# A change to a kernel

A Trainium2 kernel in raw Bass. Each change is traced through the code before it is run; then its result is given, and at the end why.

## The kernel

This version passes the check below. Lines that stand in the diff are not repeated here, as marked.

~~~python
from contextlib import ExitStack
import concourse.bass as bass
from concourse import mybir
F32 = mybir.dt.float32
F32R = mybir.dt.float32r
U32 = mybir.dt.uint32
ALU = mybir.AluOpType
ACT = mybir.ActivationFunctionType
AX_X = mybir.AxisListType.X
P = 128
EULER = 2.718281828459045
EPS_TOPK = 1e-08
EPS_NORM = 1e-08
def build(nc, x, cond, gate_w, gate_b, time_w, time_b, ew1, eb1, ew2, eb2, sw1, sb1, sw2, sb2, mod_w, out):
    B, L, D = x.shape
    E = gate_w.shape[1]
    H = sw1.shape[1]
    R = L // D
    RH = R // 2
    DC = D // P
    IC = D // P
    HC = H // P
    HALF = RH * D
    SLOTS = 2
    SEG = 3
    HEAD = L // 3
    WRIST = 2 * (L // 3)
    NOT_WRIST, NOT_HEAD = 1, 2
    GROUPS = 2 * B
    COEF = SLOTS * SEG + SEG * E
    AGG = 3
    assert HALF == 512 and B == 2 and E == 4 and DC == 2 and R == 4
    STEPS = GROUPS * (1 + SLOTS)
# ... lines 34 to 40 stand in the diff
        ends = [[0, -(-(HEAD - r) // R), -(-(WRIST - r) // R), D] for r in range(half * RH, half * RH + RH)]
        runs = []
        for s in range(SEG):
            spans = [(e[s], e[s + 1]) for e in ends]
            if len(set(spans)) == 1:
                runs.append((s, 0, RH, *spans[0]))
            else:
                runs += [(s, n, 1, *span) for n, span in enumerate(spans)]
        return runs
    with ExitStack() as ctx:
        def sb(name, shape, dt=F32):
            return ctx.enter_context(nc.sbuf_tensor(name, shape, dt))
        def sem(name):
            return ctx.enter_context(nc.semaphore(name))
        x_raw = sb("x_raw", [P, B, 2, IC, HALF])
        acc = sb("acc", [P, DC, GROUPS * HALF])
        x_hi = sb("x_hi", [P, DC, GROUPS * HALF], F32R)
        x_lo = sb("x_lo", [P, DC, GROUPS * HALF], F32R)
        gelu = sb("gelu", [P, G_RING, HALF])
        h_hi = sb("h_hi", [P, H_RING, HALF], F32R)
        h_lo = sb("h_lo", [P, H_RING, HALF], F32R)
        w1_raw = sb("w1_raw", [P, DC, H])
        w2_raw = sb("w2_raw", [P, HC, D])
        w1_hi = sb("w1_hi", [P, 2, DC, HC, P], F32R)
        w1_lo = sb("w1_lo", [P, 2, DC, HC, P], F32R)
        w2_hi = sb("w2_hi", [P, 2, HC, D], F32R)
        w2_lo = sb("w2_lo", [P, 2, HC, D], F32R)
# ... lines 68 to 76 stand in the diff
        time_b_sb = sb("time_b_sb", [B, 2 * E])
        cond_col = sb("cond_col", [P, DC, B])
        silu_t = sb("silu_t", [P, DC, B])
        silu_e = sb("silu_e", [P, DC, B])
        silu = sb("silu", [P, DC, B])
        base_e = sb("base_e", [P, E])
        lg = sb("lg", [B, 3 * E])
        lt = sb("lt", [B, 8, E])
        prob = sb("prob", [B, 8])
        top = sb("top", [B, 8])
        top_i = sb("top_i", [B, 8], U32)
        rt = sb("rt", [B, 8, SLOTS])
        ident2 = sb("ident2", [B, B])
        iota_e = sb("iota_e", [B, E])
        seg_mask = sb("seg_mask", [B, 2, E])
        coef_row = sb("coef_row", [B, COEF])
        coef_diag = sb("coef_diag", [B, B, COEF])
        coef = sb("coef", [P, B, COEF])
        bias_t = sb("bias_t", [P, B, SEG, E])
        bias_s = sb("bias_s", [P, DC, B, SEG])
        bias = sb("bias", [P, DC, B, SEG])
        mod_raw = sb("mod_raw", [P, DC, D])
        mod_y = sb("mod_y", [P, IC, B])
        mod_t = sb("mod_t", [P, B, IC, D])
        mod_hi = sb("mod_hi", [P, B, IC, D], F32R)
        mod_lo = sb("mod_lo", [P, B, IC, D], F32R)
        mod_sq = sb("mod_sq", [P, B, IC, D])
        norm_sq = sb("norm_sq", [P, B * DC])
        minus_half = sb("minus_half", [P, B * DC])
        minus_one = sb("minus_one", [B, 1])
        norm = sb("norm", [P, B * DC])
        rows = sb("rows", [P, IC, HALF])
        rows_hi = sb("rows_hi", [P, IC, HALF], F32R)
        rows_lo = sb("rows_lo", [P, IC, HALF], F32R)
        y = sb("y", [P, DC, HALF])
        ident = sb("ident", [P, P])
        ones = sb("ones", [P, P])
        hid = [ctx.enter_context(nc.psum_tensor(f"hid{n}", [P, HALF], F32)) for n in range(HID_RING)]
        mlp = [ctx.enter_context(nc.psum_tensor(f"mlp{n}", [P, HALF], F32)) for n in range(DC)]
        extra = [ctx.enter_context(nc.psum_tensor(f"extra{n}", [P, HALF], F32)) for n in range(2)]
        x_landed = [sem(f"x_landed{g}") for g in range(GROUPS)]
        w1_landed = sem("w1_landed")
        w2_landed = sem("w2_landed")
        b1_landed = [sem(f"b1_landed{n}") for n in range(LOADS)]
        cond_landed = sem("cond_landed")
        router_landed = sem("router_landed")
        b2_landed = sem("b2_landed")
        mod_landed = sem("mod_landed")
        pool_step = sem("pool_step")
        dve_step = sem("dve_step")
        consts_ready = sem("consts_ready")
        silu_exp_ready = sem("silu_exp_ready")
        silu_ready = sem("silu_ready")
        sw_hi_ready = sem("sw_hi_ready")
# ... lines 131 to 148 stand in the diff
        diag_ready = sem("diag_ready")
        mod_ready = sem("mod_ready")
        norm_sq_ready = sem("norm_sq_ready")
        norm_ready = sem("norm_ready")
        rows_copied = sem("rows_copied")
        rows_ready = sem("rows_ready")
        y_ready = sem("y_ready")
        stored = sem("stored")
        block = ctx.enter_context(nc.Block())
# ... lines 158 to 165 stand in the diff
        def span(g, dc=None):
            return slice(g * HALF, (g + 1) * HALF)
        w1_src = [sw1.rearrange("(c p) h -> p c h", p=P), ew1.rearrange("e (c p) h -> e p c h", p=P)]
        w2_src = [sw2.rearrange("(p j) d -> p j d", j=HC), ew2.rearrange("e (p j) d -> e p j d", j=HC)]
        b1_src = [sb1.rearrange("(p j) -> p j", j=HC), eb1.rearrange("e (p j) -> e p j", j=HC)]
        x_src = x.rearrange("b (c p f r) d -> b f p c (r d)", p=P, f=2, r=RH)
        out_dst = out.rearrange("b (c p f r) d -> b f p c (r d)", p=P, f=2, r=RH)
        @block.sync
        def _(sp):
# ... lines 175 to 191 stand in the diff
            for g in range(GROUPS):
                for oc in range(DC):
                    sp.wait_ge(y_ready, DC * g + oc + 1)
                    sp.dma_start(out_dst[g // 2, g % 2][:, oc], y[:, oc]).then_inc(stored, 16)
            sp.wait_ge(stored, 16 * DC * GROUPS)
        @block.gpsimd
        def _(pool):
            chain = [0]
            def link(ins):
                chain[0] += 1
# ... lines 202 to 224 stand in the diff
            g.memset(seg_mask[:, 0, NOT_HEAD:NOT_HEAD + 1], 0.0)
            g.memset(seg_mask[:, 1, NOT_WRIST:NOT_WRIST + 1], 0.0)
            g.memset(prob[:], -1.0).then_inc(consts_ready, 1)
            pool.wait_ge(consts_ready, 1)
            pool.wait_ge(cond_landed, 16 * B)
            link(g.tensor_scalar(silu_t[:], cond_col[:], -1.0, None, ALU.mult))
# ... lines 231 to 238 stand in the diff
            link(g.tensor_scalar(lt[:, 3], lt[:, 1], 1.0, None, ALU.add))
            link(g.tensor_tensor(lt[:, 4], lt[:, 0], lt[:, 3], ALU.mult))
            link(g.tensor_tensor(lt[:, 4], lt[:, 4], lt[:, 2], ALU.add))
            link(g.tensor_scalar(rt[:, 0, 0:1], lt[:, 4, 0:1], lt[:, 4, 1:2], lt[:, 4, 2:3], ALU.max, ALU.max))
            link(g.tensor_scalar(rt[:, 0, 0:1], rt[:, 0, 0:1], lt[:, 4, 3:4], None, ALU.max))
            link(g.tensor_scalar(lt[:, 5], lt[:, 4], rt[:, 0, 0:1], None, ALU.subtract))
            link(g.tensor_tensor(lt[:, 6], base_e[0:B, :], lt[:, 5], ALU.pow))
            link(g.tensor_tensor(rt[:, 7], lt[:, 6, 0:2], lt[:, 6, 2:4], ALU.add))
            link(g.tensor_tensor(rt[:, 0, 1:2], rt[:, 7, 0:1], rt[:, 7, 1:2], ALU.add))
            link(g.tensor_tensor(rt[:, 0, 0:1], rt[:, 0, 1:2], minus_one[:, 0:1], ALU.pow))
            g.tensor_scalar(prob[:, 0:E], lt[:, 6], rt[:, 0, 0:1], None, ALU.mult).then_inc(prob_ready, 1)
            pool.wait_ge(top_ready, 1)
            link(g.tensor_tensor(rt[:, 1, 0:1], top[:, 0:1], top[:, 1:2], ALU.add))
            link(g.tensor_scalar(rt[:, 1, 0:1], rt[:, 1, 0:1], EPS_TOPK, None, ALU.add))
            link(g.tensor_tensor(rt[:, 1, 1:2], rt[:, 1, 0:1], minus_one[:, 0:1], ALU.pow))
            link(g.tensor_scalar(rt[:, 2], top[:, 0:SLOTS], rt[:, 1, 1:2], None, ALU.mult))
            link(g.tensor_copy(rt[:, 3], top_i[:, 0:SLOTS]))
            link(g.tensor_scalar(rt[:, 4], rt[:, 3], float(NOT_HEAD), -1.0, ALU.is_equal, ALU.mult))
            link(g.tensor_scalar(rt[:, 5], rt[:, 3], float(NOT_WRIST), -1.0, ALU.is_equal, ALU.mult))
            link(g.tensor_scalar(rt[:, 4:6], rt[:, 4:6], 1.0, None, ALU.add))
            by_slot = coef_row[:, 0:SLOTS * SEG].rearrange("b (s g) -> b s g", g=SEG)
            by_expert = coef_row[:, SLOTS * SEG:].rearrange("b (g e) -> b g e", e=E)
            g.tensor_tensor(by_slot[:, :, 0], rt[:, 2], rt[:, 4], ALU.mult)
            g.tensor_tensor(by_slot[:, :, 1], rt[:, 2], rt[:, 5], ALU.mult)
            g.tensor_copy(by_slot[:, :, 2], rt[:, 2])
            for s in range(SLOTS):
                link(g.tensor_scalar(lt[:, s], iota_e[:], rt[:, 3, s:s + 1], rt[:, 2, s:s + 1],
                                     ALU.is_equal, ALU.mult))
            link(g.tensor_tensor(by_expert[:, 2], lt[:, 0], lt[:, 1], ALU.add))
            link(g.tensor_tensor(by_expert[:, 0], by_expert[:, 2], seg_mask[:, 0], ALU.mult))
            link(g.tensor_tensor(by_expert[:, 1], by_expert[:, 2], seg_mask[:, 1], ALU.mult))
            for b in range(B):
                last = g.tensor_scalar(coef_diag[:, b], coef_row[:], ident2[:, b:b + 1], None, ALU.mult)
            last.then_inc(diag_ready, 1)
            for n in range(1, LOADS):
                if n == 2:
# ... lines 275 to 281 stand in the diff
                for c in range(DC):
                    link(g.tensor_copy(w1_hi[:, u, c], src[:, c]))
                    g.tensor_tensor(w1_lo[:, u, c], src[:, c], w1_hi[:, u, c].bitcast(F32), ALU.subtract).then_inc(w1_ready, 1)
                pool.wait_ge(w2_landed, 16 * (n + 1))
                if n in LAST_STEP_OF_BUFFER:
                    pool.wait_ge(h_used, HC * LAST_STEP_OF_BUFFER[n])
                for c in range(2):
                    js = slice(c * HC // 2, (c + 1) * HC // 2)
                    link(g.tensor_copy(w2_hi[:, u, js], w2_raw[:, js]))
# ... lines 291 to 323 stand in the diff
                nc.scalar.activation(w2_hi[:, 0, js], w2_raw[:, js], ACT.Copy).then_inc(sw_hi_ready, 1)
            def extras(names):
                for name in names:
                    if name[0] == "x":
                        copy_x(int(name[1]))
                    elif name[0] == "T":
                        copy_rows(name)
            for t in range(STEPS):
                load = UNITS[t // 2][0]
                for j in range(HC):
                    n = HC * t + j
                    act.wait_ge(hidden_ready, n + 1)
                    if n >= G_RING:
                        act.wait_ge(h_ready, n - G_RING + 1)
                    if j == 0:
                        act.wait_ge(b1_landed[load], 16)
                    nc.scalar.activation(gelu[:, n % G_RING], hid[n % HID_RING][:], ACT.Gelu_apprx_tanh,
                                         bias=b1[:, load, j:j + 1]).then_inc(gelu_ready, 1)
                    extras(hooks(t, j))
            extras(TAIL)
        @block.vector
        def _(dve):
            chain = [0]
            def link(ins):
                chain[0] += 1
# ... lines 349 to 368 stand in the diff
                        if load == 0:
                            last = v.scalar_tensor_tensor(out=to, in0=of, scalar=bias[:, c, b, s:s + 1], in1=to,
                                                          op0=ALU.add, op1=ALU.add)
                        else:
# ... lines 373 to 388 stand in the diff
                        dve.wait_ge(coef_ready, 1)
                        dve.wait_ge(b2_landed, 16 * (1 + E))
                        for c in range(DC):
                            link(v.tensor_tensor(bias_t[:], coef[:, :, SLOTS * SEG:].rearrange("p b (g e) -> p b g e", e=E),
                                                 eb2_col[:, c, :].unsqueeze(1).unsqueeze(1).to_broadcast([P, B, SEG, E]), ALU.mult))
                            link(v.tensor_reduce(bias_s[:, c], bias_t[:], AX_X, ALU.add))
                            v.tensor_scalar(bias[:, c], bias_s[:, c], sb2_col[:, c:c + 1], None, ALU.add).then_inc(bias_ready, 1)
                    elif name == "modT":
                        dve.wait_ge(cond_landed, 16 * B)
                        link(v.tensor_scalar(mod_y[:], cond_col[:], float(D) ** -0.5, None, ALU.mult))
                        for b in range(B):
                            for c in range(IC):
                                v.tensor_scalar(mod_t[:, b, c], extra[0][:, c * D:(c + 1) * D], mod_y[:, c, b:b + 1],
                                                None, ALU.mult).then_inc(mod_scaled, 1)
                        dve.wait_ge(mod_scaled, B * IC)
                        v.tensor_tensor(mod_sq[:], mod_t[:], mod_t[:], ALU.mult).then_inc(mod_ready, 1)
                        v.tensor_copy(mod_hi[:], mod_t[:]).then_inc(mod_ready, 1)
                        dve.wait_ge(mod_ready, 2)
                        v.tensor_tensor(mod_lo[:], mod_t[:], mod_hi[:], ALU.subtract).then_inc(mod_ready, 1)
                    elif name == "normsq":
                        v.tensor_scalar(norm_sq[:], extra[0][:, 0:B * DC], EPS_NORM, None, ALU.add).then_inc(norm_sq_ready, 1)
                    elif name[0] == "T":
                        f = 2 * int(name[1]) + int(name[2])
                        for c in range(IC):
                            dve.wait_ge(rows_copied, IC * f + c + 1)
                            link(v.tensor_copy(rows_hi[:, c], rows[:, c]))
                            v.tensor_tensor(rows_lo[:, c], rows[:, c], rows_hi[:, c], ALU.subtract).then_inc(rows_ready, 1)
                    elif name[0] == "M":
# ... lines 417 to 441 stand in the diff
                    extras(["coef"])
                if t > 0:
                    add_step(t - 1)
                for j in range(HC):
                    n = HC * t + j
                    if n >= H_RING:
                        dve.wait_ge(h_used, n - H_RING + 1)
                    dve.wait_ge(gelu_ready, n + 1)
                    v.tensor_copy(h_hi[:, n % H_RING], gelu[:, n % G_RING]).then_inc(h_hi_ready, 1)
                    dve.wait_ge(h_hi_ready, n + 1)
# ... lines 452 to 457 stand in the diff
                        chain[0] += 1
                        dve.wait_ge(dve_step, chain[0])
                        v.max_index(top_i[:], top[:], prob[:]).then_inc(top_ready, 1)
            add_step(STEPS - 1)
# ... lines 462 to 473 stand in the diff
                if k == 0:
                    return
                was = USES[k - 1]
                if was[0] == "x":
                    pe.wait_ge(x_copied, DC * (int(was[1]) + 1))
                elif was[0] == "T":
                    pe.wait_ge(rows_copied, IC * (2 * int(was[1]) + int(was[2]) + 1))
                elif was[0] == "M":
                    pe.wait_ge(y_ready, DC * (2 * int(was[1]) + int(was[2]) + 1))
# ... lines 483 to 492 stand in the diff
                        pe.wait_ge(x_landed[grp], 16)
                        for c in range(DC):
                            for r in range(RH):
                                for i in range(IC):
# ... lines 497 to 523 stand in the diff
                    elif name == "coef":
                        pe.wait_ge(diag_ready, 1)
                        last = nc.tensor.matmul(extra[0][:, 0:B * COEF], ones[0:B, :],
                                                coef_diag[:].rearrange("b c k -> b (c k)"), start=True, stop=True)
                    elif name == "modT":
                        pe.wait_ge(mod_landed, 16)
                        for i in range(IC):
                            for o in range(DC):
                                k = i * D + o * P
                                last = nc.tensor.transpose(extra[0][:, k:k + P], mod_raw[:, o, i * P:(i + 1) * P], ident[:])
                    elif name == "normsq":
                        pe.wait_ge(mod_ready, 1)
                        for b in range(B):
                            for o in range(DC):
                                k = b * DC + o
                                for i in range(IC):
                                    last = nc.tensor.matmul(extra[0][:, k:k + 1], mod_sq[:, b, i, o * P:(o + 1) * P],
# ... lines 541 to 563 stand in the diff
                grp = 2 * b + t % 2
                u = load % 2
# ... lines 566 to 604 stand in the diff
        'L0_cond_sw2', 'L0_cond_sb2', 'L1_cond_weight']
_OUTS = [((2, 1024, 256), 'float32')]
def kernel(**inputs):
    import numpy as _np
    import concourse.bacc as _bacc
    from concourse import mybir as _mybir
    from concourse.bass_utils import run_bass_kernel_spmd as _run
    nc = _bacc.Bacc("TRN2", target_bir_lowering=False, num_devices=1)
    arrays, args = {}, []
    for name in _INS:
        a = _np.ascontiguousarray(inputs[name])
        arrays[f"in_{name}_dram"] = a
        args.append(nc.dram_tensor(f"in_{name}_dram", a.shape, _mybir.dt.from_np(a.dtype), kind="ExternalInput").ap())
    for i, (shape, dtype) in enumerate(_OUTS):
        dt = _mybir.dt.from_np(_np.dtype(dtype))
        args.append(nc.dram_tensor(f"out_{i}_dram", shape, dt, kind="ExternalOutput").ap())
    build(nc, *args)
    r = _run(nc, [arrays], core_ids=[0])
    return r.results[0]["out_0_dram"]
~~~

## The check

Each version is built for the chip and then run in the instruction-level simulator with its race detector on. The run must end, and the outputs must be finite and agree with the reference within bounds. A version can fail by a data race, a semaphore race, a deadlock, NaN or inf, wrong values, a read of memory that it has not written, or a refusal by the build. The simulator fills memory that was never written with NaN and refuses most reads of bytes that still belong to an earlier tile.

## Change 1, to the kernel above

~~~diff
--- before.py
+++ after.py
@@ -34,7 +34,7 @@
     LOADS = 1 + B * SLOTS
     H_RING, HID_RING, G_RING = 4, 4, 3
     LAG = 3
-    USES = ["x0", "x1", "agg", "logits", "coef", "x2", "x3", "modT", "normsq",
+    USES = ["x0", "x1", "x2", "x3", "logits", "coef", "modT", "normsq",
             "T00", "M00", "T01", "M01", "T10", "M10", "T11", "M11"]
     USE = {name: n for n, name in enumerate(USES)}
     def segments(half):
@@ -68,9 +68,11 @@
         b1 = sb("b1", [P, LOADS, HC])
         eb2_col = sb("eb2_col", [P, DC, E])
         sb2_col = sb("sb2_col", [P, DC])
-        agg_w = sb("agg_w", [P, R, IC, AGG])
-        agg_t = sb("agg_t", [P, R, IC])
-        gate_in = sb("gate_in", [P, AGG, DC, B])
+        RUNS = 3
+        run_sum = sb("run_sum", [P, SEG, DC, B, RUNS])
+        seg_sum = sb("seg_sum", [P, SEG, DC, B])
+        avg_w = sb("avg_w", [P, AGG, DC, E])
+        seg_w = sb("seg_w", [P, SEG, DC, E])
         gate_w_sb = sb("gate_w_sb", [P, AGG, DC, E])
         time_w_sb = sb("time_w_sb", [P, DC, 2 * E])
         gate_b_sb = sb("gate_b_sb", [B, E])
@@ -131,18 +133,24 @@
         w1_ready = sem("w1_ready")
         w2_ready = sem("w2_ready")
         x_copied = sem("x_copied")
-        x_ready = sem("x_ready")
+        x_ready = [sem(f"x_ready{g}") for g in range(GROUPS)]
+        sw1_landed = [sem(f"sw1_landed{c}") for c in range(DC)]
+        ident_ready = sem("ident_ready")
+        seg_w_ready = sem("seg_w_ready")
+        seg_sum_ready = sem("seg_sum_ready")
+        rows_in_psum = sem("rows_in_psum")
+        conv_ready = sem("conv_ready")
         hidden_ready = sem("hidden_ready")
         gelu_ready = sem("gelu_ready")
         h_hi_ready = sem("h_hi_ready")
         h_ready = sem("h_ready")
+        step_ready = sem("step_ready")
         h_used = sem("h_used")
         acc_ready = sem("acc_ready")
         extra_ready = sem("extra_ready")
         coef_ready = sem("coef_ready")
         bias_ready = sem("bias_ready")
         mod_scaled = sem("mod_scaled")
-        gate_in_ready = sem("gate_in_ready")
         logits_ready = sem("logits_ready")
         prob_ready = sem("prob_ready")
         top_ready = sem("top_ready")
@@ -158,8 +166,8 @@
         UNITS = [(0, 0), (0, 1)] + [(1 + b * SLOTS + s, b) for b in range(B) for s in range(SLOTS)]
         LAST_STEP_OF_BUFFER = {2: 4, 3: 6, 4: 8}
         def hooks(t, j):
-            return {(0, 1): ["x1"], (0, 3): ["agg"], (0, 5): ["logits"], (1, 0): ["coef"], (1, 5): ["x2"],
-                    (2, 4): ["x3"], (3, 2): ["modT"], (3, 6): ["normsq"],
+            return {(0, 0): ["x1"], (0, 1): ["x2", "sum0"], (0, 2): ["x3", "sum1"], (0, 3): ["sum2"],
+                    (0, 4): ["sum3"], (0, 5): ["logits"], (1, 0): ["coef"], (3, 2): ["modT"], (3, 6): ["normsq"],
                     (7, 2): ["T00"], (7, 6): ["M00"], (8, 2): ["T01"], (8, 6): ["M01"],
                     (11, 2): ["T10"], (11, 6): ["M10"]}.get((t, j), [])
         TAIL = ["T11", "M11"]
@@ -175,17 +183,29 @@
             def load_x(g):
                 sp.dma_start(x_raw[:, g // 2, g % 2], x_src[g // 2, g % 2]).then_inc(x_landed[g], 16)
             load_x(0)
-            sp.dma_start(w1_raw[:], w1_src[0]).then_inc(w1_landed, 16)
+            for c in range(DC):
+                sp.dma_start(w1_raw[:, c], w1_src[0][:, c]).then_inc(sw1_landed[c], 16)
+            sp.dma_start(b1[:, 0, :], b1_src[0]).then_inc(b1_landed[0], 16)
             sp.dma_start(w2_raw[:], w2_src[0]).then_inc(w2_landed, 16)
             for g in range(1, GROUPS):
                 load_x(g)
+            with nc.allow_non_contiguous_dma(reason="a few hundred numbers, onto partitions"):
+                for b in range(B):
+                    sp.dma_start(cond_col[:, :, b], cond[b].rearrange("(c p) -> p c", p=P)).then_inc(cond_landed, 16)
+                sp.dma_start(gate_w_sb[:], gate_w.rearrange("(a c p) e -> p a c e", a=AGG, p=P)).then_inc(router_landed, 16)
+                sp.dma_start(time_w_sb[:], time_w.rearrange("(c p) e -> p c e", p=P)).then_inc(router_landed, 16)
+                sp.dma_start(gate_b_sb[:], gate_b.rearrange("(a e) -> a e", a=1).to_broadcast([B, E])).then_inc(router_landed, 16)
+                sp.dma_start(time_b_sb[:], time_b.rearrange("(a e) -> a e", a=1).to_broadcast([B, 2 * E])).then_inc(router_landed, 16)
+                sp.dma_start(sb2_col[:], sb2.rearrange("(c p) -> p c", p=P)).then_inc(b2_landed, 16)
+                for e in range(E):
+                    sp.dma_start(eb2_col[:, :, e], eb2[e].rearrange("(c p) -> p c", p=P)).then_inc(b2_landed, 16)
             sp.dma_start(mod_raw[:], mod_w[0, :, :, 0].rearrange("(c p) i -> p c i", p=P)).then_inc(mod_landed, 16)
             sp.wait_ge(top_ready, 1)
             for n in range(1, LOADS):
                 b, s = (n - 1) // SLOTS, (n - 1) % SLOTS
                 e = sp.value_load(top_i[b:b + 1, s:s + 1], min_val=0, max_val=E - 1)
                 sp.dma_start(b1[:, n, :], b1_src[1][bass.ds(e, 1)].rearrange("e p j -> p (e j)")).then_inc(b1_landed[n], 16)
-                sp.wait_ge(w1_ready, 2 * n)
+                sp.wait_ge(w1_ready, 2 * DC + 2 * (n - 1))
                 sp.dma_start(w1_raw[:], w1_src[1][bass.ds(e, 1)].rearrange("e p c h -> p (e c) h")).then_inc(w1_landed, 16)
                 sp.wait_ge(w2_ready, 2 * n)
                 sp.dma_start(w2_raw[:], w2_src[1][bass.ds(e, 1)].rearrange("e p j d -> p (e j) d")).then_inc(w2_landed, 16)
@@ -202,23 +222,16 @@
                 ins.then_inc(pool_step, 1)
                 pool.wait_ge(pool_step, chain[0])
             g = nc.gpsimd
+            link(g.memset(ident[:], 0.0))
+            g.affine_select(out=ident[:], in_=ident[:], compare_op=ALU.not_equal, fill=1.0, base=0,
+                            pattern=[[-1, P]], channel_multiplier=1).then_inc(ident_ready, 1)
+            pool.wait_ge(ident_ready, 1)
             g.memset(ones[:], 1.0)
-            link(g.memset(ident[:], 0.0))
-            link(g.affine_select(out=ident[:], in_=ident[:], compare_op=ALU.not_equal, fill=1.0, base=0,
-                                 pattern=[[-1, P]], channel_multiplier=1))
             g.tensor_copy(ident2[:], ident[0:B, 0:B])
             g.memset(base_e[:], EULER)
             g.memset(minus_half[:], -0.5)
             g.memset(minus_one[:], -1.0)
-            token = dict(pattern=[[1, R], [P * R, IC]], channel_multiplier=R)
-            link(g.memset(agg_w[:, :, :, 0], 1.0 / L))
-            link(g.memset(agg_w[:, :, :, 1], 1.0 / (L - (WRIST - HEAD))))
-            link(g.affine_select(out=agg_t[:], in_=agg_w[:, :, :, 1], compare_op=ALU.is_ge, fill=0.0,
-                                 base=-WRIST, **token))
-            link(g.affine_select(out=agg_w[:, :, :, 2], in_=agg_w[:, :, :, 1], compare_op=ALU.is_ge, fill=0.0,
-                                 base=-HEAD, **token))
-            link(g.tensor_tensor(agg_w[:, :, :, 1], agg_w[:, :, :, 1], agg_w[:, :, :, 2], ALU.subtract))
-            link(g.tensor_tensor(agg_w[:, :, :, 1], agg_w[:, :, :, 1], agg_t[:], ALU.add))
+            g.memset(run_sum[:], 0.0)
             for e in range(E):
                 g.memset(iota_e[:, e:e + 1], float(e))
             link(g.memset(seg_mask[:], 1.0))
@@ -231,8 +244,19 @@
             flat = "p c b -> p (c b)"
             g.tensor_tensor(silu_e[:].rearrange(flat), base_e[:, 0:DC * B], silu_t[:].rearrange(flat),
                             ALU.pow).then_inc(silu_exp_ready, 1)
+            pool.wait_ge(router_landed, 64)
+            for a, tokens in enumerate((L, L - (WRIST - HEAD), L - HEAD)):
+                last = g.tensor_scalar(avg_w[:, a], gate_w_sb[:, a], 1.0 / tokens, None, ALU.mult)
+            link(last)
+            link(g.tensor_tensor(seg_w[:, 0], avg_w[:, 0], avg_w[:, 1], ALU.add))
+            g.tensor_tensor(seg_w[:, 1], avg_w[:, 0], avg_w[:, 2], ALU.add)
+            g.tensor_tensor(seg_w[:, 2], seg_w[:, 0], avg_w[:, 2], ALU.add).then_inc(seg_w_ready, 1)
+            for grp in range(1, GROUPS):
+                pool.wait_ge(x_copied, DC * (grp + 1))
+                for c in range(DC):
+                    g.tensor_tensor(x_lo[:, c, span(grp)], acc[:, c, span(grp)], x_hi[:, c, span(grp)],
+                                    ALU.subtract).then_inc(x_ready[grp], 1)
             pool.wait_ge(logits_ready, 1)
-            pool.wait_ge(router_landed, 64)
             link(g.tensor_tensor(lt[:, 0], lg[:, 0:E], gate_b_sb[:], ALU.add))
             link(g.tensor_tensor(lt[:, 1:3], lg[:, E:3 * E].rearrange("b (a e) -> b a e", a=2),
                                  time_b_sb[:].rearrange("b (a e) -> b a e", a=2), ALU.add))
@@ -275,7 +299,7 @@
                     pool.wait_ge(norm_sq_ready, 1)
                     g.tensor_tensor(norm[:], norm_sq[:], minus_half[:], ALU.pow).then_inc(norm_ready, 1)
                 u = n % 2
-                pool.wait_ge(w1_landed, 16 * (n + 1))
+                pool.wait_ge(w1_landed, 16 * n)
                 if n in LAST_STEP_OF_BUFFER:
                     pool.wait_ge(hidden_ready, HC * LAST_STEP_OF_BUFFER[n])
                 src = w1_raw[:].rearrange("p c (m j) -> p c j m", j=HC)
@@ -291,33 +315,23 @@
                     g.tensor_tensor(w2_lo[:, u, js], w2_raw[:, js], w2_hi[:, u, js].bitcast(F32), ALU.subtract).then_inc(w2_ready, 1)
         @block.scalar
         def _(act):
-            with nc.allow_non_contiguous_dma(reason="a few hundred numbers, onto partitions"):
-                for b in range(B):
-                    act.dma_start(cond_col[:, :, b], cond[b].rearrange("(c p) -> p c", p=P)).then_inc(cond_landed, 16)
-                act.dma_start(b1[:, 0, :], b1_src[0]).then_inc(b1_landed[0], 16)
-                act.dma_start(gate_w_sb[:], gate_w.rearrange("(a c p) e -> p a c e", a=AGG, p=P)).then_inc(router_landed, 16)
-                act.dma_start(time_w_sb[:], time_w.rearrange("(c p) e -> p c e", p=P)).then_inc(router_landed, 16)
-                act.dma_start(gate_b_sb[:], gate_b.rearrange("(a e) -> a e", a=1).to_broadcast([B, E])).then_inc(router_landed, 16)
-                act.dma_start(time_b_sb[:], time_b.rearrange("(a e) -> a e", a=1).to_broadcast([B, 2 * E])).then_inc(router_landed, 16)
-                act.dma_start(sb2_col[:], sb2.rearrange("(c p) -> p c", p=P)).then_inc(b2_landed, 16)
-                for e in range(E):
-                    act.dma_start(eb2_col[:, :, e], eb2[e].rearrange("(c p) -> p c", p=P)).then_inc(b2_landed, 16)
             w1_src_j = w1_raw[:].rearrange("p c (m j) -> p c j m", j=HC)
-            act.wait_ge(w1_landed, 16)
+            def copy_x(grp):
+                act.wait_ge(extra_ready, USE[f"x{grp}"] + 1)
+                for c in range(DC):
+                    nc.scalar.activation(x_hi[:, c, span(grp)], extra[c][:], ACT.Copy)
+                    nc.scalar.activation(acc[:, c, span(grp)], extra[c][:], ACT.Copy).then_inc(x_copied, 1)
+            def copy_rows(name):
+                f = 2 * int(name[1]) + int(name[2])
+                for c in range(IC):
+                    act.wait_ge(rows_in_psum, IC * f + c + 1)
+                    nc.scalar.activation(rows[:, c], extra[c][:], ACT.Copy).then_inc(rows_copied, 1)
+            copy_x(0)
             for q in range(2):
                 js = slice(q * HC // 2, (q + 1) * HC // 2)
                 for c in range(DC):
-                    last = nc.scalar.activation(w1_hi[:, 0, c, js], w1_src_j[:, c, js], ACT.Copy)
-                last.then_inc(sw_hi_ready, 1)
-            def copy_x(grp):
-                act.wait_ge(extra_ready, USE[f"x{grp}"] + 1)
-                for c in range(DC):
-                    nc.scalar.activation(acc[:, c, span(grp)], extra[c][:], ACT.Copy).then_inc(x_copied, 1)
-            def copy_rows(name):
-                act.wait_ge(extra_ready, USE[name] + 1)
-                for c in range(IC):
-                    nc.scalar.activation(rows[:, c], extra[c][:], ACT.Copy).then_inc(rows_copied, 1)
-            copy_x(0)
+                    act.wait_ge(sw1_landed[c], 16)
+                    nc.scalar.activation(w1_hi[:, 0, c, js], w1_src_j[:, c, js], ACT.Copy).then_inc(sw_hi_ready, 1)
             act.wait_ge(w2_landed, 16)
             for q in range(2):
                 js = slice(q * HC // 2, (q + 1) * HC // 2)
@@ -349,20 +363,27 @@
                 ins.then_inc(dve_step, 1)
                 dve.wait_ge(dve_step, chain[0])
             v = nc.vector
-            def split_x(grp):
-                for c in range(DC):
-                    dve.wait_ge(x_copied, DC * grp + c + 1)
-                    link(v.tensor_copy(x_hi[:, c, span(grp)], acc[:, c, span(grp)]))
-                    v.tensor_tensor(x_lo[:, c, span(grp)], acc[:, c, span(grp)], x_hi[:, c, span(grp)],
-                                    ALU.subtract).then_inc(x_ready, 1)
+            def sum_tokens(grp):
+                b, half = grp // 2, grp % 2
+                dve.wait_ge(x_copied, DC * (grp + 1))
+                for n, (s, r, rs, i0, i1) in enumerate(segments(half)):
+                    run = sum(q[0] == s for q in segments(half)[:n]) + half * sum(q[0] == s for q in segments(0))
+                    tokens = acc[:, :, span(grp)].rearrange("p c (r i) -> p c r i", r=RH)[:, :, r:r + rs, i0:i1]
+                    last = v.tensor_reduce(run_sum[:, s, :, b, run], tokens, mybir.AxisListType.XY, ALU.add)
+                if grp == GROUPS - 1:
+                    link(last)
+                    v.tensor_reduce(seg_sum[:], run_sum[:], AX_X, ALU.add).then_inc(seg_sum_ready, 1)
             def add_step(t):
                 load, b = UNITS[t // 2]
                 half = t % 2
-                dve.wait_ge(h_used, HC * (t + 1))
                 if t == 0:
                     dve.wait_ge(bias_ready, DC)
                 g0 = (2 * b + half) * HALF
                 for c in range(DC):
+                    if c < DC - 1:
+                        dve.wait_ge(step_ready, t + 1)
+                    else:
+                        dve.wait_ge(h_used, HC * (t + 1))
                     for s, r, rs, i0, i1 in segments(half):
                         to = acc[:, c, g0:g0 + HALF].rearrange("p (r i) -> p r i", r=RH)[:, r:r + rs, i0:i1]
                         of = mlp[c][:].rearrange("p (r i) -> p r i", r=RH)[:, r:r + rs, i0:i1]
@@ -373,16 +394,17 @@
                             k = (load - 1) % SLOTS * SEG + s
                             last = v.scalar_tensor_tensor(out=to, in0=of, scalar=coef[:, b, k:k + 1], in1=to,
                                                           op0=ALU.mult, op1=ALU.add)
-                last.then_inc(acc_ready, 1)
+                    last.then_inc(acc_ready, 1)
             def extras(names):
                 for name in names:
                     if name[0] == "x":
-                        split_x(int(name[1]))
                         continue
-                    dve.wait_ge(extra_ready, USE[name] + 1)
-                    if name == "agg":
-                        v.tensor_copy(gate_in[:], extra[0][:, 0:DC * B * AGG].rearrange("p (c b a) -> p a c b", c=DC, b=B)).then_inc(gate_in_ready, 1)
-                    elif name == "logits":
+                    if name[:3] == "sum":
+                        sum_tokens(int(name[3]))
+                        continue
+                    if name in ("logits", "coef", "modT", "normsq"):
+                        dve.wait_ge(extra_ready, USE[name] + 1)
+                    if name == "logits":
                         v.tensor_copy(lg[:], extra[0][0:B, 0:3 * E]).then_inc(logits_ready, 1)
                     elif name == "coef":
                         v.tensor_copy(coef[:].rearrange("p b k -> p (b k)"), extra[0][:, 0:B * COEF]).then_inc(coef_ready, 1)
@@ -417,25 +439,25 @@
                         b, f = int(name[1]), 2 * int(name[1]) + int(name[2])
                         dve.wait_ge(norm_ready, 1)
                         for c in range(DC):
+                            dve.wait_ge(conv_ready, DC * f + c + 1)
                             if f > 0:
                                 dve.wait_ge(stored, 16 * DC * f)
                             v.scalar_tensor_tensor(out=y[:, c], in0=extra[c][:], scalar=norm[:, b * DC + c:b * DC + c + 1],
                                                    in1=rows[:, c], op0=ALU.mult, op1=ALU.add).then_inc(y_ready, 1)
-            dve.wait_ge(silu_exp_ready, 1)
-            link(v.tensor_scalar(silu_t[:], silu_e[:], 1.0, None, ALU.add))
-            link(v.reciprocal(silu_e[:], silu_t[:]))
-            v.tensor_tensor(silu[:], silu_e[:], cond_col[:], ALU.mult).then_inc(silu_ready, 1)
+            for c in range(DC):
+                dve.wait_ge(x_copied, c + 1)
+                v.tensor_tensor(x_lo[:, c, span(0)], acc[:, c, span(0)], x_hi[:, c, span(0)],
+                                ALU.subtract).then_inc(x_ready[0], 1)
             w1_src_j = w1_raw[:].rearrange("p c (m j) -> p c j m", j=HC)
             for q in range(2):
                 js = slice(q * HC // 2, (q + 1) * HC // 2)
-                dve.wait_ge(sw_hi_ready, q + 1)
                 for c in range(DC):
-                    last = v.tensor_tensor(w1_lo[:, 0, c, js], w1_src_j[:, c, js], w1_hi[:, 0, c, js], ALU.subtract)
-                last.then_inc(w1_ready, 1)
-            split_x(0)
+                    dve.wait_ge(sw_hi_ready, DC * q + c + 1)
+                    v.tensor_tensor(w1_lo[:, 0, c, js], w1_src_j[:, c, js], w1_hi[:, 0, c, js],
+                                    ALU.subtract).then_inc(w1_ready, 1)
             for q in range(2):
                 js = slice(q * HC // 2, (q + 1) * HC // 2)
-                dve.wait_ge(sw_hi_ready, 2 + q + 1)
+                dve.wait_ge(sw_hi_ready, 2 * DC + q + 1)
                 v.tensor_tensor(w2_lo[:, 0, js], w2_raw[:, js], w2_hi[:, 0, js], ALU.subtract).then_inc(w2_ready, 1)
             for t in range(STEPS):
                 if t == 1:
@@ -452,6 +474,11 @@
                     v.tensor_tensor(h_lo[:, n % H_RING], gelu[:, n % G_RING], h_hi[:, n % H_RING],
                                     ALU.subtract).then_inc(h_ready, 1)
                     extras([name for name in hooks(t, j) if name != "coef"])
+                    if (t, j) == (0, 3):
+                        dve.wait_ge(silu_exp_ready, 1)
+                        link(v.tensor_scalar(silu_t[:], silu_e[:], 1.0, None, ALU.add))
+                        link(v.reciprocal(silu_e[:], silu_t[:]))
+                        v.tensor_tensor(silu[:], silu_e[:], cond_col[:], ALU.mult).then_inc(silu_ready, 1)
                     if (t, j) == (0, HC - 1):
                         dve.wait_ge(prob_ready, 1)
                         v.max(top[:], prob[:]).then_inc(dve_step, 1)
@@ -462,12 +489,12 @@
             extras(TAIL)
         @block.tensor
         def _(pe):
-            def product(to, pairs):
+            def product(to, pairs, first=True, final=True):
                 last = len(pairs) - 1
                 for k, ((s_hi, s_lo), (m_hi, m_lo)) in enumerate(pairs):
-                    nc.tensor.matmul(to, s_hi, m_hi, start=(k == 0), stop=False)
+                    nc.tensor.matmul(to, s_hi, m_hi, start=(first and k == 0), stop=False)
                     nc.tensor.matmul(to, s_hi, m_lo, start=False, stop=False)
-                    ins = nc.tensor.matmul(to, s_lo, m_hi, start=False, stop=(k == last))
+                    ins = nc.tensor.matmul(to, s_lo, m_hi, start=False, stop=(final and k == last))
                 return ins
             def free_extra(name):
                 k = USE[name]
@@ -483,10 +510,12 @@
                 elif was == "modT":
                     pe.wait_ge(mod_scaled, B * IC)
                 else:
-                    pe.wait_ge({"agg": gate_in_ready, "logits": logits_ready, "coef": coef_ready,
+                    pe.wait_ge({"logits": logits_ready, "coef": coef_ready,
                                 "normsq": norm_sq_ready}[was], 1)
             def extras(names):
                 for name in names:
+                    if name[:3] == "sum":
+                        continue
                     free_extra(name)
                     if name[0] == "x":
                         grp = int(name[1])
@@ -497,27 +526,14 @@
                                     k = (r * IC + i) * P
                                     last = nc.tensor.transpose(extra[c][:, k:k + P],
                                                                x_raw[:, grp // 2, grp % 2, i, r * D + c * P:r * D + (c + 1) * P], ident[:])
-                    elif name == "agg":
-                        for grp in range(GROUPS):
-                            pe.wait_ge(x_landed[grp], 16)
-                        for c in range(DC):
-                            for b in range(B):
-                                k = (c * B + b) * AGG
-                                n = 0
-                                for r in range(R):
-                                    for i in range(IC):
-                                        n += 1
-                                        last = nc.tensor.matmul(extra[0][:, k:k + AGG],
-                                                                x_raw[:, b, r // RH, i, r % RH * D + c * P:r % RH * D + (c + 1) * P],
-                                                                agg_w[:, r, i], start=(n == 1), stop=(n == R * IC))
                     elif name == "logits":
-                        pe.wait_ge(gate_in_ready, 1)
-                        pe.wait_ge(router_landed, 64)
+                        pe.wait_ge(seg_sum_ready, 1)
+                        pe.wait_ge(seg_w_ready, 1)
                         pe.wait_ge(silu_ready, 1)
-                        for a in range(AGG):
+                        for a in range(SEG):
                             for c in range(DC):
-                                nc.tensor.matmul(extra[0][0:B, 0:E], gate_in[:, a, c], gate_w_sb[:, a, c],
-                                                 start=(a + c == 0), stop=(a == AGG - 1 and c == DC - 1))
+                                nc.tensor.matmul(extra[0][0:B, 0:E], seg_sum[:, a, c], seg_w[:, a, c],
+                                                 start=(a + c == 0), stop=(a == SEG - 1 and c == DC - 1))
                         for c in range(DC):
                             last = nc.tensor.matmul(extra[0][0:B, E:3 * E], silu[:, c], time_w_sb[:, c],
                                                     start=(c == 0), stop=(c == DC - 1))
@@ -541,23 +557,31 @@
                                                             ones[:, 0:1], start=(i == 0), stop=(i == IC - 1))
                     elif name[0] == "T":
                         b, f = int(name[1]), int(name[2])
-                        pe.wait_ge(acc_ready, 2 * (SLOTS * b + SLOTS + B - 1) + f + 1)
-                        for i in range(IC):
-                            for r in range(RH):
-                                for c in range(DC):
+                        t = 2 * (SLOTS * b + SLOTS + B - 1) + f
+                        for c in range(DC):
+                            pe.wait_ge(acc_ready, DC * t + c + 1)
+                            for i in range(IC):
+                                for r in range(RH):
                                     k = (2 * b + f) * HALF + r * D + i * P
                                     last = nc.tensor.transpose(extra[i][:, r * D + c * P:r * D + (c + 1) * P],
                                                                acc[:, c, k:k + P], ident[:])
+                                if c == DC - 1:
+                                    last.then_inc(rows_in_psum, 1)
+                        continue
                     elif name[0] == "M":
                         b, f = int(name[1]), int(name[2])
-                        pe.wait_ge(rows_ready, IC * (2 * b + f + 1))
                         pe.wait_ge(mod_ready, 3)
-                        for o in range(DC):
-                            os = slice(o * P, (o + 1) * P)
-                            last = product(extra[o][:], [((mod_hi[:, b, i, os], mod_lo[:, b, i, os]), (rows_hi[:, i], rows_lo[:, i]))
-                                                         for i in range(IC)])
+                        for i in range(IC):
+                            pe.wait_ge(rows_ready, IC * (2 * b + f) + i + 1)
+                            for o in range(DC):
+                                os = slice(o * P, (o + 1) * P)
+                                last = product(extra[o][:], [((mod_hi[:, b, i, os], mod_lo[:, b, i, os]), (rows_hi[:, i], rows_lo[:, i]))],
+                                               first=(i == 0), final=(i == IC - 1))
+                                if i == IC - 1:
+                                    last.then_inc(conv_ready, 1)
+                        continue
                     last.then_inc(extra_ready, 1)
-            pe.wait_ge(consts_ready, 1)
+            pe.wait_ge(ident_ready, 1)
             extras(["x0"])
             for t in range(STEPS):
                 load, b = UNITS[t // 2]
@@ -566,39 +590,44 @@
                 def first(j):
                     n = HC * t + j
                     if j == 0:
-                        pe.wait_ge(x_ready, DC * (grp + 1))
-                    if load == 0 and j in (0, HC // 2):
-                        pe.wait_ge(w1_ready, 1 + j // (HC // 2))
-                    elif load and j == 0:
-                        pe.wait_ge(w1_ready, 2 * (load + 1))
+                        pe.wait_ge(x_ready[grp], DC)
+                    if load and j == 0:
+                        pe.wait_ge(w1_ready, 2 * DC + 2 * load)
                     if n >= HID_RING:
                         pe.wait_ge(gelu_ready, n - HID_RING + 1)
-                    product(hid[n % HID_RING][:], [((w1_hi[:, u, c, j], w1_lo[:, u, c, j]),
-                                                    (x_hi[:, c, span(grp)], x_lo[:, c, span(grp)]))
-                                                   for c in range(DC)]).then_inc(hidden_ready, 1)
-                def second(j):
+                    for c in range(DC):
+                        if t == 0 and j % (HC // 2) == 0:
+                            pe.wait_ge(w1_ready, j // (HC // 2) * DC + c + 1)
+                        last = product(hid[n % HID_RING][:], [((w1_hi[:, u, c, j], w1_lo[:, u, c, j]),
+                                                               (x_hi[:, c, span(grp)], x_lo[:, c, span(grp)]))],
+                                       first=(c == 0), final=(c == DC - 1))
+                    last.then_inc(hidden_ready, 1)
+                def second(j, c):
                     n = HC * t + j
-                    if load == 0 and j in (0, HC // 2):
+                    if t == 0 and j % (HC // 2) == 0:
                         pe.wait_ge(w2_ready, 1 + j // (HC // 2))
                     elif load and j == 0:
                         pe.wait_ge(w2_ready, 2 * (load + 1))
                     if j == 0 and t > 0:
-                        pe.wait_ge(acc_ready, t)
+                        pe.wait_ge(acc_ready, DC * (t - 1) + c + 1)
                     pe.wait_ge(h_ready, n + 1)
-                    q = n % HID_RING
-                    for c in range(DC):
-                        cs = slice(c * P, (c + 1) * P)
-                        nc.tensor.matmul(mlp[c][:], w2_hi[:, u, j, cs], h_hi[:, q], start=(j == 0), stop=False)
-                        nc.tensor.matmul(mlp[c][:], w2_hi[:, u, j, cs], h_lo[:, q], start=False, stop=False)
-                        last = nc.tensor.matmul(mlp[c][:], w2_lo[:, u, j, cs], h_hi[:, q], start=False, stop=(j == HC - 1))
-                    last.then_inc(h_used, 1)
+                    q = n % H_RING
+                    cs = slice(c * P, (c + 1) * P)
+                    last = product(mlp[c][:], [((w2_hi[:, u, j, cs], w2_lo[:, u, j, cs]), (h_hi[:, q], h_lo[:, q]))],
+                                   first=(j == 0), final=(j == HC - 1))
+                    if c == DC - 1:
+                        last.then_inc(h_used, 1)
+                    elif j == HC - 1:
+                        last.then_inc(step_ready, 1)
                 for j in range(HC):
                     first(j)
                     extras(hooks(t, j))
                     if j >= LAG:
-                        second(j - LAG)
-                for j in range(HC - LAG, HC):
-                    second(j)
+                        for c in range(DC):
+                            second(j - LAG, c)
+                for c in range(DC):
+                    for j in range(HC - LAG, HC):
+                        second(j, c)
             extras(TAIL)
 _INS = ['x', 'cond_1024', 'L0_cond_gate_w', 'L0_cond_gate_b', 'L0_cond_time_w', 'L0_cond_time_b',
         'L0_cond_ew1', 'L0_cond_eb1', 'L0_cond_ew2', 'L0_cond_eb2', 'L0_cond_sw1', 'L0_cond_sb1',
~~~

### Trace

1. Hunks in order.
 - `USES`: "agg" goes; the order is x0..x3, logits, coef, modT, normsq, then T/M.
 - SBUF: `agg_w`, `agg_t`, `gate_in` out; `run_sum`, `seg_sum`, `avg_w`, `seg_w` in.
 - Semaphores: `x_ready` becomes one per group; new are `sw1_landed`, `ident_ready`, `seg_w_ready`, `seg_sum_ready`, `rows_in_psum`, `conv_ready`, `step_ready`.
 - `hooks`: x1..x3 earlier, `sum0`..`sum3` added.
 - SP: shared w1 in two DMAs; the small loads move here from ACT; the w1 wait is renumbered.
 - Pool: `ident` first with its own semaphore; `g.memset(run_sum[:], 0.0)`; `avg_w`/`seg_w`; `x_lo` of groups 1 to 3; the w1 wait is renumbered.
 - ACT: writes `x_hi` and `acc`; `copy_rows` waits `rows_in_psum`.
 - DVE: `sum_tokens`, per-c `add_step`, group 0's `x_lo`, silu moved to (0,3).
 - PE: `product` flags, T and M reordered, start wait on `ident_ready`, `second(j, c)`.

2. `extra_ready` count. T and M now `continue`, so only x0..x3, logits, coef, modT, normsq increment it: values 1 to 8. ACT's x waits use USE+1 = 1..4, and DVE's waits use 5..8. T/M users wait on `rows_in_psum` and `conv_ready` instead: for f=0, 1 and 2; for f=3, 7 and 8. These agree.

3. `w1_ready`. DVE makes four increments (q, c), and SP's first expert load waits `2 * DC + 2 * (n - 1)` = 4. Pool's n=1 waits `w1_landed` 16, which only that load provides, so Pool's increments cannot stand in for DVE's. n=2 waits 6, n=4 waits 10; PE waits 4+2*load, that is 6..12. At t=0 PE waits 1,2 at j=0 and 3,4 at j=4. `sw_hi_ready` gives 1..4 for w1 and 5,6 for w2, matching `2 * DC + q + 1`. Closed.

4. Does `x_copied`, attached only to the `acc` copy, also cover the `x_hi` copy before it? The Trainium skill states that ScalarE's queue is strict FIFO, and the replaced code likewise hung one increment on the last of two w1 copies. Each bank of `extra` is reused only after the previous use's `x_copied`: x1 waits 2, x2 waits 4, x3 waits 6, logits waits 8.

5. `add_step` and `mlp`. c=0 waits `step_ready` t+1, raised by `second(7, 0)`; c=1 waits `h_used` 8(t+1). PE may then be writing `mlp[1]` while DVE reads `mlp[0]`; these are separate PSUM tensors of 512 fp32, one bank each (4+2+2 = 8 banks). The next step's `second(0, c)` waits `acc_ready` 2(t-1)+c+1: t=1 gives 1,2; t=11 gives 21,22. The ring holds as well: h slot n needs `h_used` n-3, delivered by `second(n-4, 1)`, at PE's iteration n-1 within a step.

6. Pool's `x_lo` against later writes of `acc`: group 1 is read after `x_copied` 4, and `x_ready[1]` = 2 gates PE's t=1, whose results gate DVE's `add_step(1)`. Groups 2 and 3 follow the same chain at t=2 and t=3. `x_hi` is given to Pool without the bitcast used for `w1_hi`; it is a 4-byte SBUF operand, and the Trainium skill does not say more on this.

7. Segments: HEAD=341, WRIST=682. For half 0, the r=0 ends are 0,86,171,256 and the r=1 ends 0,85,171,256; so segments 0 and 1 give two runs each and segment 2 one. Half 1 (r=2,3) has ends 0,85,170,256 for both, one run per segment. Run indices: segments 0 and 1 use 0,1 then 2; segment 2 uses 0 then 1, and its run 2 relies on the memset zero. No index reaches RUNS=3. Weights: segment 0 gets avg0+avg1, segment 1 avg0+avg2, segment 2 all three, which matches the divisors L, L-(WRIST-HEAD), L-HEAD.

8. Who orders the memset of `run_sum` before its DVE writes? The writer on Pool is `g.memset(run_sum[:], 0.0)`, with no increment of its own, placed after `pool.wait_ge(ident_ready, 1)`. The next Pool increments outside its own `pool_step` chain are `consts_ready` and then `silu_exp_ready`. The DVE writer is `v.tensor_reduce(run_sum[:, s, :, b, run], tokens, ...)`, first run by `sum0` at hook (0,1).

9. Every wait DVE has met by `sum0`:
 - `x_copied` 1,2 (ACT). ACT's `copy_x(0)` waits `extra_ready` 1 (PE), and PE waits `ident_ready` and `x_landed`.
 - `sw_hi_ready` 1..6 (ACT, from DMA semaphores).
 - `gelu_ready` 1,2 (ACT, from `hidden_ready`). PE's `first` waits `x_ready[0]` and `w1_ready`, both raised by DVE at this point.
 - `h_hi_ready` 1,2, DVE's own.
 The only Pool event in this closure is `ident_ready`, raised by the affine_select, which precedes the memset in Pool's program. It therefore says nothing about the memset.

10. Could a later wait cover it in time? `dve.wait_ge(silu_exp_ready, 1)` would, since Pool raises it after its own wait on `consts_ready`. It stands under `if (t, j) == (0, 3)`, after that iteration's `extras`. So `sum0` at (0,1), `sum1` at (0,2) and `sum2` at (0,3) all run before it; only `sum3` is covered. `seg_w_ready` is waited on by PE only at logits, (0,5). The old PE start wait on `consts_ready`, which would have carried the order through x0, is the line the diff replaces with `ident_ready`. DVE's old opening wait on `silu_exp_ready` is gone too.

11. Do the bytes overlap? The memset covers the whole tile; `sum0` writes b=0 runs 0 and 1 of segments 0 and 1 and run 0 of segment 2. The overlap is certain. If the memset landed late it would erase sums, so this is a true write-write hazard. In ordinary timing the memset probably comes early, leaving the values right, but no semaphore makes it so.

12. Some other readers of Pool constants: `ones` is read by PE in coef after `diag_ready`, and `ident2` and `minus_half` are Pool's own. These close.

13. T and M: T00 at (7,2) waits `acc_ready` 13,14 from `add_step(6)`, run at DVE's t=7 start; T11 waits 23,24, ahead of DVE's tail extras. M's two accumulation groups lie in different banks, so interleaving i and o clears nothing. `rows` is rewritten only after `y_ready`. No cycle appears: logits at (0,5) waits `sum3` after n=4, whose hidden and `h_used` 1 are already issued by PE, and whose gelu ACT runs after that hidden.

14. Weighing. Counts, segments, banks and slot reuse hold. The one fault found is the unordered pair on `run_sum`: Pool's memset against DVE's `tensor_reduce` in sum0 to sum2. It is present on every schedule as a missing order, so the race detector is expected to report it before any output is compared. The remaining doubt is whether the detector flags a pair far apart in simulated time. The forecast is a data race.

Verdict before the run: it fails with a data race (chance of passing: 14 in 100).

### Result

The version failed with a data race.

~~~text
RaceCondition: Single-core race (core 0)
WRITE(run_sum) without proper synchronization with prior op WRITE(run_sum) which is Pool instruction #13, but this WRITE is only synchronized with Pool instructions through #7.
Prior Instruction I-191 :  PL Memset out=[dt.float32@run_sum_set:[[36, 128], [1, 36]]] mode=Const constant=0 
Current Instruction I-719 : DVE TensorReduce wait:S[x_copied]>=2 out=[dt.float32@run_sum_set:[[36, 128], [6, 2]]] in=[dt.float32@acc_set:[[4096, 128], [2048, 2], [256, 1], [1, 86]]] op=AluOpType.add axis=AxisListType.XY 
~~~

## Trying a fix

Steps 8 to 10 found it. Pool #13, I-191, is the 36-element memset of `run_sum`; DVE's I-719 is `sum0`'s first reduce, whose `x_copied` wait reaches Pool only through #7. DVE needs an order after the memset: a wait on `consts_ready`, raised later in Pool's program.

~~~diff
--- before.py
+++ after.py
@@ -366,4 +366,5 @@
             def sum_tokens(grp):
                 b, half = grp // 2, grp % 2
+                dve.wait_ge(consts_ready, 1)
                 dve.wait_ge(x_copied, DC * (grp + 1))
                 for n, (s, r, rs, i0, i1) in enumerate(segments(half)):
~~~

`consts_ready` is raised once, by the memset of `prob`, after the memset of `run_sum`, so all four sums become ordered behind it. No semaphore count changes. Printed Pool code before that increment waits only on Pool's own steps, so a cycle is unlikely. The remaining risk is a second fault that the early race hid, such as in the regrouped T and M steps or in the segment weights. Chance of passing: 82 in 100.

The patched version passed the check.

The run confirms the order from Pool's memset to the sums in the simulator; the patched version was not run on a chip. It cures the fault. The first sum now waits for Pool's `iota_e`, `seg_mask` and `prob` memsets as well; the waits of the later sums add no order. Clearing `run_sum` ahead of the affine_select that raises `ident_ready` would also do (not run).

## Why change 1 failed

The rule is from the Trainium skill's big-picture page: engines run in parallel and synchronize only through semaphores, and unsynced access to the same memory is a real hazard. Before the change, PE's start on `consts_ready` and DVE's opening wait on `silu_exp_ready` would each have carried this order.

On a chip a late memset would erase sums already written. The short memset would probably finish first, but nothing ensures it (not run).

The trace in hindsight. Steps 8 to 10 decided it: "The only Pool event in this closure is `ident_ready`", with `silu_exp_ready` waited on only after `sum2`.

Steps 3 and 5 took HC as 8 ("`h_used` 8(t+1)"); H is not printed, so that is a guess, which the finding does not need.

The result settles step 14's doubt: the detector does flag the pair. The passing run of the patched version supports the closings of steps 2 to 7 and 13 in the simulator only.

To carry over. When a wait is narrowed to an earlier event, as `consts_ready` to `ident_ready`, or moved later, as DVE's wait on `silu_exp_ready`, list every initialisation that it ordered and every one that the change adds, and find the wait or chain of waits that orders each before its first use on another engine.
